# A change to a kernel

A Trainium2 kernel in raw Bass. Each change is traced through the code before it is run; then its result is given, and at the end why.

## The inputs

The reference program's inputs, by name, type and shape:

~~~text
x: float32 [8192, 128]
adj: float32 [8192, 8192]
L0_gnn_weight: float32 [128, 128]
L1_gnn_W_msg: float32 [128, 128]
L1_gnn_b_msg: float32 [128]
L1_gnn_W_ih: float32 [384, 128]
L1_gnn_W_hh: float32 [384, 128]
L1_gnn_b_ih: float32 [384]
L1_gnn_b_hh: float32 [384]
~~~

## The kernel

This version passes the check below. Parts that the changes do not touch are left out, as marked.

~~~python
import concourse.bass as bass
from concourse import mybir
from contextlib import ExitStack
def gnn_resnorm_kernel(nc, adj_blocks, x_t, x, w0, wmsg_t, b_msg, wih_t, whh_t, b_ih, b_hh, out):
    f32, f32r = mybir.dt.float32, mybir.dt.float32r
    ALU, ACT = mybir.AluOpType, mybir.ActivationFunctionType
    D = 128
    N = x.shape[0]
    W = 512
    NT = N // W
    KC = W // 128
    LN_EPS, DEG_EPS = 1e-5, 1e-6
    NP, NU, WP = N // 1024, 32, 1024
    BAND = (0, 2)
    LATE = 3
    SELF_PANELS = 2
# ... lines 17 to 22 left out
    def stage_products(P):
        return [(R, j) for R in range(P, NP) for j in range(4 * P - 4, 4 * P)] if P else []
# ... lines 25 to 31 left out
        body = [t for _, _, t in mixed]
        cut = min(len(body), 14 if P else 24)
        return body[:cut] + kept + body[cut:] + tail
    T1 = [t for P in range(NP) for t in stage_units(P)]
    NT1 = len(T1)
    at1 = {t: n for n, t in enumerate(T1)}
    row_ends = {P: max(n for n, t in enumerate(T1) if t[0] == P) for P in range(NP)}
    before_degrees = {P: stage_products(P)[:max(0, len(stage_products(P)) - LATE)] for P in range(NP)}
    after_degrees = {P: stage_products(P)[len(before_degrees[P]):] for P in range(NP)}
    burst = {P: ([(P - 1, j) for j in range(4 * P, 4 * P + 4)] if P - 1 in BAND else []) +
                [(P, j) for j in range(4 * P, 4 * P + 4)] for P in range(NP)}
    products = []
    for P in range(NP):
        products += before_degrees[P] + after_degrees[P] + burst[P]
    product_no = {t: n + 1 for n, t in enumerate(products)}
    group_of, groups = {}, []
    for t in products:
        if not groups or groups[-1][0] != t[0]:
            groups.append((t[0], []))
        groups[-1][1].append(t)
# ... lines 52 to 59 stand in the diff
        stage_of += [P] * len(stage_units(P))
    xt_after = {stage_first[P] + len(stage_units(P)) // 2: P + 1 for P in range(NP - 1)}
    xt_after[2] = 0
# ... lines 63 to 71 stand in the diff
    at_pe, at_sum, xt_next, to_fold = 0, 0, None, None
    while at_pe < len(pe_work) or at_sum < NT1:
        ready = []
        if xt_next is not None:
            if xt_next == 0 or xt_next - 1 in supported:
                ready.append((max(now["sp"], supported.get(xt_next - 1, 0) + REUSE), 3, "xt", xt_next))
        elif len(slot_of1) < NT1:
            frees = []
            for s in range(15):
                m = holder.get(s)
                if m is None:
                    frees.append((0.0, s))
                elif m in summed and (T1[m] in multiplied or not early_unit(*T1[m])):
                    frees.append((max(summed[m], multiplied.get(T1[m], 0)) + REUSE, s))
            if frees:
                t, s = min(frees)
                ready.append((max(now["sp"], t), 3, "load", s))
        if at_pe < len(pe_work):
            kind, of = pe_work[at_pe]
            if kind == "product":
                g = group_of[of]
                needs = [landed.get(at1[of])] + [left.get(g - 2)] * (g >= 2 and groups[g][1][0] == of)
            else:
                needs = [{"support": xt_there, "degrees": folded, "features": featured}[kind].get(of)]
            if None not in needs:
                ready.append((max([now["pe"]] + needs), 2, kind, of))
        if to_fold is not None:
            ready.append((now["dve"], -1, "fold", to_fold))
        elif at_sum in landed:
            ready.append((max(now["dve"], landed[at_sum]), 1, "sum", at_sum))
        begin, _, kind, of = min(ready)
        at_pe += kind in ("product", "degrees", "features", "support")
        if kind == "load":
            n = len(slot_of1)
            slot_of1.append(of)
            before1.append(holder.get(of))
            holder[of] = n
            now["sp"] = begin + 1
            landed[n] = now["sp"] + LANDS
            xt_next = xt_after.get(n)
        elif kind == "xt":
            now["sp"] = begin + 0.5
# ... lines 114 to 120 stand in the diff
        elif kind == "degrees":
            now["pe"] = begin + DEGREES
            featured[of] = now["pe"] + FEATURE
        elif kind == "features":
            now["pe"] = begin
        elif kind == "support":
            now["pe"] = supported[of] = begin + SUPPORT
        elif kind == "sum":
            P = stage_of[of]
            now["dve"] = begin + (SUM_FIRST if of == own_first[P] else SUM if T1[of][0] == P else
                                  SUM / 2 if T1[of][1] == 0 else SUM_LOW)
            summed[of] = now["dve"]
            at_sum += 1
# ... lines 134 to 140 stand in the diff
    place = dict(zip(sorted(freed_at, key=lambda s: freed_at[s]), first_needed))
    slot_of1 = [place[s] for s in slot_of1]
    held = {place[s]: n for s, n in holder.items()}
    count, loads1 = {s: 0 for s in range(15)}, []
    for s in slot_of1:
        count[s] += 1
        loads1.append(count[s])
    whole = [i for i in range(NT) if all(early(i, k) for k in range(NT))]
    rows2 = [i for i in range(NT - 1, -1, -1) if i not in whole]
    rows3 = [10, 2, 12, 0, 11, 1, 14, 7, 3, 4, 15, 6, 8, 5, 9, 13]
    T2 = [(i, k) for i in rows2 for k in range(NT - 1, -1, -1) if not early(i, k)]
    N2 = len(T2)
    end2 = {i: max(n for n, t in enumerate(T2) if t[0] == i) for i in rows2}
    start2 = {i: min(n for n, t in enumerate(T2) if t[0] == i) for i in rows2}
    T2 += [(i, k) for i in rows3 for k in range(NT - 1, -1, -1) if early(i, k)]
    NN = len(T2)
    end3 = {i: max(n for n in range(N2, NN) if T2[n][0] == i) for i in rows3}
    start3 = {i: min(n for n in range(N2, NN) if T2[n][0] == i) for i in rows3}
    gru_at, g = {}, -100
    for i in rows3:
        g = max(end3[i], g + 9)
        gru_at[i] = g
    last_row, G, HW = rows3[-1], NT - 1, W // 2
# ... lines 164 to 171 left out
    def half(h):
        return slice(h * HW, (h + 1) * HW)
# ... lines 174 to 188 left out
    NHI = 3
# ... lines 190 to 192 left out
    with ctx:
        def sb(name, shape, dt=f32, at=ctx):
            return at.enter_context(nc.sbuf_tensor(name, shape, dt))
# ... lines 196 to 198 left out
        with ExitStack() as s:
            kept = sb("kept", [128, 8, KC * W], at=s)
        x1s = sb("x1s", [128, N // 128, 2, D], f32r)
        with ExitStack() as s:
            pool3 = sb("pool3", [128, 3, KC * W], at=s)
        hi = sb("hi", [128, NHI, KC, W], f32r)
        with ExitStack() as s:
            feat0 = sb("feat0", [128, N // 128, D], at=s)
        tall = sb("tall", [128, W])
        xin = sb("xin", [128, 2, KC, D])
        with ExitStack() as s:
            more = sb("more", [128, 2, KC * W], at=s)
        more_lo = sb("more_lo", [128, 2, KC, W], f32r)
# ... lines 212 to 214 left out
        x1th = sb("x1th", [128, W], f32r)
        with ExitStack() as s:
            msgt = sb("msgt", [128, W], at=s)
        msgl = sb("msgl", [128, W], f32r)
        rz = sb("rz", [128, KC, 2, D])
        with ExitStack() as s:
            ring = sb("ring", [128, 4, KC * W], at=s)
        lo = sb("lo", [128, 4, KC, W], f32r)
        with ExitStack() as s:
            colsum = sb("colsum", [128, 2, WP], at=s)
            xt = sb("xt", [128, WP], at=s)
# ... lines 226 to 229 left out
        x1tl = sb("x1tl", [128, W], f32r)
        msgh = sb("msgh", [128, W], f32r)
# ... lines 232 to 235 left out
        csum = y[:, :, :, :].rearrange("p a c d -> p (a c d)")
        def row_sums(R):
            return feat0[:, R * WP // 128:(R + 1) * WP // 128, :].rearrange("p c d -> p (c d)")
# ... lines 239 to 242 left out
        dege = sb("dege", [128, WP // 128])
        dinv = sb("dinv", [128, N // 128])
        mhalf = sb("mhalf", [128, WP // 128])
        eps_ln = sb("eps_ln", [128, KC, 1])
        ones = sb("ones", [128, 1])
        ident = sb("ident", [128, 128])
        w0_s = sb("w0_s", [128, D])
        wmsg_s = sb("wmsg_s", [128, D])
        wih_s = sb("wih_s", [128, 3 * D])
        bias4 = sb("bias4", [128, 4, D])
        with ExitStack() as s:
            whh_s = sb("whh_s", [128, 3 * D], at=s)
        whhl_s = sb("whhl_s", [128, 3 * D], f32r)
        bmsg_s = sb("bmsg_s", [128, 1])
        bih_s = sb("bih_s", [128, 3])
        bhh_s = sb("bhh_s", [128, 3])
        brz = sb("brz", [128, 2])
        weights = [(wmsg_s[:, :], wmsg_t), (wih_s[:, :], wih_t), (whh_s[:, :], whh_t)]
        biases = [(bih_s[:, :], b_ih), (bhh_s[:, :], b_hh), (bmsg_s[:, :], b_msg)]
        NW = len(weights)
# ... lines 263 to 274 stand in the diff
            if s < 12:
                return kept[:, s - 4]
            if s < 15:
                return pool3[:, s - 12]
            return more[:, s - 15]
        def raw(s):
            return slot(s).rearrange("p (c r) -> p c r", c=KC)
        def unit(s):
            return slot(s).rearrange("p (u r) -> p u r", u=2)
        def group_bank(g, h):
            return bank[(g + len(groups)) % 2 * 2 + h]
        def low(n):
            s = slot_of2[n]
            return lo[:, s] if s < 4 else more_lo[:, s - 15]
        slot_in = [sem(f"slot_in{s}") for s in range(17)]
        xt_in = sem("xt_in")
        xin_in = [sem(f"xin_in{s}") for s in range(2)]
        stored = [sem(f"stored{s}") for s in range(2)]
        w0_in, biases_in, weights_in = sem("w0_in"), sem("biases_in"), sem("weights_in")
        consts, zeroed = sem("consts"), sem("zeroed")
        fold_done, brz_ready = sem("fold_done"), sem("brz_ready")
        sum_done, csum_ready, deg_done, deg_ready, dinv_ready = (
            sem("sum_done"), sem("csum_ready"), sem("deg_done"), sem("deg_ready"), sem("dinv_ready"))
        supp_done, feat0_ready, prod_done, evicted, seeded, half_done, last_out = (
            sem("supp_done"), sem("feat0_ready"), sem("prod_done"), sem("evicted"), sem("seeded"),
# ... lines 300 to 310 left out
        w_hi_ready, w_split, diag_ready, bias_done, bias_ready = (
            sem("w_hi_ready"), sem("w_split"), sem("diag_ready"), sem("bias_done"), sem("bias_ready"))
# ... lines 313 to 325 left out
        def _(sp):
            def load(s, i, k):
                P, Q, rows = i // 2, k // 2, (i % 2) * W
                for h in range(2):
                    src = adj_blocks[P * 8 + (P - Q) % 8, 2 * (k % 2) + h, :, :, rows:rows + W]
                    sp.dma_start(raw(s)[:, 2 * h:2 * h + 2, :], src).then_inc(slot_in[s], 16)
            def load_xt(P):
                if P:
                    sp.wait_ge(supp_done, P)
                sp.dma_start(xt[:, :], x_t[:, P * WP:(P + 1) * WP]).then_inc(xt_in, 16)
# ... lines 336 to 339 left out
            for n, (P, j) in enumerate(T1):
                if before1[n] is not None:
                    slot_free1(before1[n])
                s = slot_of1[n]
                sp.dma_start(unit(s), adj_blocks[P * NP + (P - j // 4) % NP, j % 4]).then_inc(slot_in[s], 16)
                if n in xt_after:
                    load_xt(xt_after[n])
            for n, (i, k) in enumerate(T2):
                s = slot_of2[n]
                if before2[n] is not None:
                    sp.wait_ge(tile_done, before2[n] + 1)
                elif s in held:
                    slot_free1(held[s])
                else:
                    sp.wait_ge(lo_ready, N2)
                load(s, i, k)
            for h in range(2):
                c = last_row * KC + 2 * h
                sp.wait_ge(out_ready, G + 1 + h)
                sp.dma_start(out_rows[:, c:c + 2, :], y[:, G % 2, 2 * h:2 * h + 2, :]).then_inc(last_stored, 16)
            sp.wait_ge(last_stored, 32)
        @block.tensor
# ... lines 362 to 380 stand in the diff
                if begins and g >= NP:
# ... lines 382 to 403 stand in the diff
            support(0)
            pe.wait_ge(diag_ready, 2)
            pe.matmul(bank[6][:, :], y[:, 1, 0, :], y[:, 0, :, :].rearrange("p q d -> p (q d)"), start=True, stop=True)\
              .then_inc(bias_done, 1)
            def half_product(P, j, h):
                n, g = at1[(P, j)], group_of[(P, j)]
                if h == 1:
                    pe.wait_ge(slot_in[slot_of1[n]], loads1[n] * 16)
                for u in range(2):
                    mm = pe.matmul(group_bank(g, h)[:, :], feat0[:, j * 2 + u, :],
                                   unit(slot_of1[n])[:, u, h * W:(h + 1) * W], start=False,
                                   stop=j == 4 * P + 3 and u == 1, skip_group_check=True)
                if h == 0:
                    mm.then_inc(prod_done, 1)
                elif j == 4 * P + 3:
                    mm.then_inc(half_done, 1)
            for P in range(NP):
# ... lines 421 to 435 stand in the diff
            def layer(n, stationary, acc, start, stop):
                for c in range(KC):
                    fh, fl = stationary(c)
                    ah, al = hi[:, n % NHI, c, :], low(n)[:, c, :]
                    pe.matmul(acc[:, :], fh, ah, start=start and c == 0, stop=False, skip_group_check=True)
                    pe.matmul(acc[:, :], fh, al, start=False, stop=False, skip_group_check=True)
                    mm = pe.matmul(acc[:, :], fl, ah, start=False, stop=stop and c == KC - 1, skip_group_check=True)
                    if c == 1 and n >= N2:
                        mm.then_inc(half_tile, 1)
                return mm
            def layer0(n):
                i, k = T2[n]
                j = rows2.index(i)
                pe.wait_ge(lo_ready, n + 1)
                if n == start2[i] and j < 2:
                    group_left(pe, len(groups) - 2)
                if n == start2[i] and j >= 2:
                    pe.wait_ge(tall_ready, j - 1)
                layer(n, lambda c: (f0[:, n % 2, c, 0, :], f0[:, n % 2, c, 1, :]), acc0[j % 2],
                      n == start2[i], n == end2[i]).then_inc(first_done, 1)
            def layer1(n):
                i, k = T2[n]
                if n >= N2:
                    j = len(rows2) + rows3.index(i)
                    begin, stop = n == start3[i], n == end3[i]
                    pe.wait_ge(lo_ready, n + 1)
                else:
# ... lines 463 to 469 stand in the diff
                    pe.wait_ge(agg_ready, j - len(rows2) - 1)
                pe.wait_ge(x1_whole, norm_no[k] + 1)
                layer(n, lambda c: (x1s[:, k * KC + c, 0, :], x1s[:, k * KC + c, 1, :]), acc1[j % 2],
                      begin, stop).then_inc(tile_done, 1)
            def turn(i):
                q = norm_no[i]
                if i in whole:
                    pe.wait_ge(last_out, q + 1)
                else:
                    pe.wait_ge(tall_ready, rows2.index(i) + 1)
                if q >= 2:
                    pe.wait_ge(y_ready, q - 1)
                for c in range(KC):
                    of = part[:, i * W + c * 128:i * W + (c + 1) * 128] if i in whole else tall[:, c * 128:(c + 1) * 128]
                    mm = pe.transpose(tr[q % 2][:, c * D:(c + 1) * D], of, ident[:, :])
                mm.then_inc(turned, 1)
            def x1t_step(i):
                g = gru_no[i]
                pe.wait_ge(xsum_ready, g + 1)
                if g:
                    pe.wait_ge(x1t_split, g)
                for c in range(KC):
                    mm = pe.transpose(p_x[:, c * 128:(c + 1) * 128], xin[:, g % 2, c, :], ident[:, :])
                mm.then_inc(x1t_done, 1)
            def message(out, of):
                pe.matmul(out, wmsgh_s[:, :], msgh[:, of], start=True, stop=False, skip_group_check=True)
                pe.matmul(out, wmsgh_s[:, :], msgl[:, of], start=False, stop=False, skip_group_check=True)
                pe.matmul(out, wmsgl_s[:, :], msgh[:, of], start=False, stop=True, skip_group_check=True).then_inc(msg_done, 1)
            def msg_step(i):
# ... lines 499 to 502 left out
                message(p_msg[:, :], slice(0, W))
            def gates(c, cols, xh, xl, wh, wl, stop):
                of = slice(c * 128, (c + 1) * 128)
                pe.matmul(quad[:, c, cols], xh[:, of], wh[:, :], start=False, stop=False, skip_group_check=True)
                pe.matmul(quad[:, c, cols], xl[:, of], wh[:, :], start=False, stop=False, skip_group_check=True)
                return pe.matmul(quad[:, c, cols], xh[:, of], wl[:, :], start=False, stop=stop, skip_group_check=True)
            def h_step(i):
# ... lines 510 to 513 left out
                for c in range(KC):
                    pe.wait_ge(gates_seeded, KC * g + c + 1)
                    mm = gates(c, g_hidden, x1th, x1tl, whhh_s, whhl_s, False)
                mm.then_inc(h_done, 1)
            def gates_step(i):
                g = gru_no[i]
                pe.wait_ge(msg_split, g + 1)
                for c in range(KC):
                    mm = gates(c, g_input, msgh, msgl, wihh_s, wihl_s, True)
                mm.then_inc(gates_done, 1)
            def last_tile(n, h):
# ... lines 525 to 528 left out
                for c in range(KC):
                    ah, al = hi[:, n % NHI, c, half(h)], low(n)[:, c, half(h)]
                    fh, fl = x1s[:, k * KC + c, 0, :], x1s[:, k * KC + c, 1, :]
                    pe.matmul(acc[:, half(h)], fh, ah, start=h == 1 and n == NN - 2 and c == 0, stop=False,
                              skip_group_check=True)
                    pe.matmul(acc[:, half(h)], fh, al, start=False, stop=False, skip_group_check=True)
                    mm = pe.matmul(acc[:, half(h)], fl, ah, start=False, stop=n == NN - 1 and c == KC - 1,
                                   skip_group_check=True)
                if n == NN - 1:
                    mm.then_inc(halves_done, 1)
# ... lines 539 to 550 left out
            def last_gates(h):
                pe.wait_ge(msg_split, G + 1 + h)
                for c in (2 * h, 2 * h + 1):
                    mm = gates(c, g_input, msgh, msgl, wihh_s, wihl_s, True)
                mm.then_inc(gates_done, 1)
            turn(whole[1])
            for R, j in burst[last][2:]:
# ... lines 558 to 580 left out
                if i is not None:
                    gates_step(i)
                if n == NN - 4:
                    x1t_step(last_row)
            last_tile(NN - 2, 0)
            last_tile(NN - 1, 0)
            last_h(0)
            last_msg(0)
            last_h(1)
            last_tile(NN - 2, 1)
            last_gates(0)
            last_tile(NN - 1, 1)
            last_msg(1)
            last_gates(1)
        @block.scalar
        def _(act):
            act.dma_start(w0_s[:, :], w0).then_inc(w0_in, 16)
            for dst, src in biases:
                act.dma_start(dst, src).then_inc(biases_in, 16)
            act.wait_ge(bias_done, 1)
# ... lines 601 to 614 stand in the diff
                    return
                R = groups[g][0]
                act.wait_ge(prod_done, product_no[t])
                for h in range(2):
                    i = 2 * R + h
                    ins = act.activation(part[:, i * W:(i + 1) * W], group_bank(g, h)[:, :], ACT.Copy)
                ins.then_inc(evicted, 1)
                if NP <= g + 2 < len(groups):
                    seed(g + 2)
            def seed(g):
                R = groups[g][0]
                act.wait_ge(evicted, g - 1)
                for h in range(2):
                    i = 2 * R + h
                    ins = act.activation(group_bank(g, h)[:, :], part[:, i * W:(i + 1) * W], ACT.Copy)
                ins.then_inc(seeded, 1)
            def hi_tile(n):
                act.wait_ge(slot_in[slot_of2[n]], loads2[n] * 16)
                if n < NHI:
                    act.wait_ge(sum_done, held[12 + n] + 1)
                    if early_unit(*T1[held[12 + n]]):
                        act.wait_ge(prod_done, product_no[T1[held[12 + n]]])
                elif n < N2 + NHI:
                    act.wait_ge(tile_done, n - NHI + 1)
                else:
                    act.wait_ge(half_tile, n - NHI - N2 + 1)
                    act.activation(hi[:, n % NHI, 0:2], raw(slot_of2[n])[:, 0:2], ACT.Copy)
                    act.wait_ge(tile_done, n - NHI + 1)
                    act.activation(hi[:, n % NHI, 2:4], raw(slot_of2[n])[:, 2:4], ACT.Copy).then_inc(hi_ready, 1)
                    return
                ins = act.activation(hi[:, n % NHI], raw(slot_of2[n]), ACT.Copy)
                if n >= N2:
                    ins.then_inc(hi_ready, 1)
            def hi_f0(n):
# ... lines 649 to 655 stand in the diff
                        .then_inc(hi_ready, 1)
            def x1_hi(i):
                q = norm_no[i]
                act.wait_ge(x1_ready, q + 1)
                act.activation(x1s[:, i * KC:(i + 1) * KC, 0, :], y[:, q % 2], ACT.Copy).then_inc(x1_hi_ready, 1)
            def spill(i):
                j = rows2.index(i)
                act.wait_ge(tile_done, end2[i] + 1)
                act.wait_ge(tall_ready, j + 1)
                act.activation(part[:, i * W:(i + 1) * W], acc1[j % 2][:, :], ACT.Copy).then_inc(spilled, 1)
            def split_weights():
                act.wait_ge(weights_in, NW * 16)
                act.activation(wihh_s[:, 0:D], wih_s[:, 2 * D:3 * D], ACT.Copy)
                act.activation(wihh_s[:, D:2 * D], wih_s[:, 0:D], ACT.Copy)
                act.activation(wihh_s[:, 2 * D:3 * D], wih_s[:, D:2 * D], ACT.Copy, scale=-1.0)
                act.activation(whhh_s[:, 0:D], whh_s[:, 0:D], ACT.Copy)
                act.activation(whhh_s[:, D:2 * D], whh_s[:, D:2 * D], ACT.Copy, scale=-1.0)
                act.activation(whhh_s[:, 2 * D:3 * D], whh_s[:, 2 * D:3 * D], ACT.Copy).then_inc(w_hi_ready, 1)
            def x1t_step(i):
                g = gru_no[i]
# ... lines 676 to 678 left out
                act.activation(x1th[:, :], p_x[:, :], ACT.Copy).then_inc(x1t_ready, 1)
            def seed_gates(i, c):
                g = gru_no[i]
                if g == 0:
                    act.wait_ge(y_ready, NT)
                    act.wait_ge(bias_ready, 1)
                else:
                    act.wait_ge(npre_ready, g)
                act.activation(quad[:, c, :], bias4[:, :, :].rearrange("p q d -> p (q d)"), ACT.Copy).then_inc(gates_seeded, 1)
            def split_message_weights():
                act.wait_ge(y_ready, NT)
                act.activation(wmsgh_s[:, :], wmsg_s[:, :], ACT.Copy).then_inc(wmsg_hi, 1)
            def agg_step(i):
# ... lines 692 to 695 left out
                act.activation(msgh[:, :], tall[:, :], ACT.Copy).then_inc(agg_hi, 1)
            def last_agg(h):
                act.wait_ge(agg_ready, G + 1 + h)
                act.wait_ge(gates_done, G)
                act.activation(msgh[:, half(h)], tall[:, half(h)], ACT.Copy).then_inc(agg_hi, 1)
            def msg_step(i):
                g = gru_no[i]
                act.wait_ge(msg_done, g + 1)
                act.activation(msgt[:, :], p_msg[:, :], ACT.Relu, bias=bmsg_s[:, 0:1]).then_inc(msg_ready, 1)
                act.activation(msgh[:, :], p_msg[:, :], ACT.Relu, bias=bmsg_s[:, 0:1]).then_inc(msg_ready, 1)
# ... lines 706 to 711 left out
            def last_relu(h):
                act.wait_ge(msg_done, G + 1 + h)
                act.activation(msgt[:, half(h)], last_msg_bank[h][:, half(0)], ACT.Relu, bias=bmsg_s[:, 0:1])\
                   .then_inc(msg_ready, 1)
                act.activation(msgh[:, half(h)], last_msg_bank[h][:, half(0)], ACT.Relu, bias=bmsg_s[:, 0:1])\
                   .then_inc(msg_ready, 1)
            def last_rz(h):
                own = slice(2 * h, 2 * h + 2)
# ... lines 720 to 722 left out
            def last_n(h):
                own = slice(2 * h, 2 * h + 2)
                act.wait_ge(npre_ready, G + 1 + h)
                act.activation(gn[:, own, :], gn[:, own, :], ACT.Tanh).then_inc(n_ready, 1)
            for P in range(NP):
                for t in before_degrees[P]:
                    leave(t)
                feature(P)
                for t in after_degrees[P] + burst[P]:
# ... lines 732 to 785 left out
        def _(dve):
            dve.memset(ones[:, :], 1.0).then_inc(zeroed, 1)
            dve.memset(mhalf[:, :], -0.5).then_inc(zeroed, 1)
            dve.memset(eps_ln[:, :, :], LN_EPS).then_inc(zeroed, 1)
            dve.wait_ge(biases_in, 48)
            dve.wait_ge(consts, 2)
            dve.tensor_tensor(brz[:, 0:1], bih_s[:, 0:1], bhh_s[:, 0:1], ALU.add)
            dve.scalar_tensor_tensor(brz[:, 1:2], bih_s[:, 1:2], -1.0, bhh_s[:, 1:2], ALU.mult, ALU.subtract)\
               .then_inc(brz_ready, 1)
            dve.memset(y[:, 1, 0, :], 1.0).then_inc(diag_ready, 1)
            dve.wait_ge(brz_ready, 1)
            for q, b in enumerate((bih_s[:, 2:3], brz[:, 0:1], brz[:, 1:2], bhh_s[:, 2:3])):
                ins = dve.tensor_scalar(y[:, 0, q, :], ident[:, :], b, 1.0, ALU.mult, ALU.mult)
            ins.then_inc(diag_ready, 1)
            def flat(tile):
                return tile.rearrange("p c r -> p (c r)")
            cs = flat(colsum[:, :, :])
            folds = 0
            for P in range(NP):
                own = [t for t in stage_units(P) if t[0] == P]
                for R, j in stage_units(P):
                    n = at1[(R, j)]
                    of = unit(slot_of1[n])
                    if n:
                        dve.wait_ge(sum_done, n)
# ... lines 811 to 817 stand in the diff
                            dve.tensor_tensor(colsum[:, 0, :], row_sums(P), of[:, 0, :], ALU.add)
                            dve.tensor_copy(colsum[:, 1, :], of[:, 1, :]).then_inc(sum_done, 1)
                    elif R == P:
                        dve.tensor_tensor(cs, cs, slot(slot_of1[n]), ALU.add).then_inc(sum_done, 1)
                    elif j == 0:
                        dve.tensor_tensor(row_sums(R), of[:, 0, :], of[:, 1, :], ALU.add).then_inc(sum_done, 1)
                    else:
                        dve.tensor_tensor(row_sums(R), row_sums(R), of[:, 0, :], ALU.add).then_inc(fold_done, 1)
                        folds += 1
                        dve.wait_ge(fold_done, folds)
                        dve.tensor_tensor(row_sums(R), row_sums(R), of[:, 1, :], ALU.add).then_inc(sum_done, 1)
# ... lines 829 to 838 stand in the diff
                ins = dve.tensor_tensor(flat(low(n)), flat(raw(slot_of2[n])), flat(hi[:, n % NHI]).bitcast(f32),
                                        ALU.subtract)
                if n < N2:
                    ins = dve.tensor_tensor(f0[:, n % 2, :, 1, :], feat0[:, k * KC:(k + 1) * KC, :],
                                            f0[:, n % 2, :, 0, :].bitcast(f32), ALU.subtract)
                ins.then_inc(lo_ready, 1)
            def norm_stats(at, src):
                for c in range(KC):
                    ins = dve.bn_stats(stats[:, at % 2, c, :], src(c))
                ins.then_inc(stats_ready, 1)
                dve.wait_ge(stats_ready, at + 1)
                for c in range(KC):
                    ins = dve.bn_aggr(mv[:, at % 2, c, :], stats[:, at % 2, c, :])
                ins.then_inc(var_ready, 1)
            def normalize(at, src, dst):
                dve.wait_ge(rstd_ready, at + 1)
                for c in range(KC):
                    ins = dve.tensor_scalar(dst(c), src(c), mv[:, at % 2, c, 0:1], rstd[:, at % 2, c, :],
                                            ALU.subtract, ALU.mult)
                return ins
            def tall_step(i):
# ... lines 860 to 863 left out
                dve.tensor_tensor(tall[:, :], part[:, i * W:(i + 1) * W], acc0[j % 2][:, :], ALU.add)\
                   .then_inc(tall_ready, 1)
            def own_step(i):
                q = norm_no[i]
                dve.wait_ge(xin_in[q % 2], (q // 2) * 16 + 16)
                for c in range(KC):
                    ins = dve.scalar_tensor_tensor(xin[:, q % 2, c, :], feat0[:, i * KC + c, :],
                                                   dinv[:, i * KC + c:i * KC + c + 1], xin[:, q % 2, c, :],
                                                   ALU.mult, ALU.add)
                ins.then_inc(own_ready, 1)
            def row_step(i):
                q = norm_no[i]
                dve.wait_ge(turned, q + 1)
                if i // 2 < SELF_PANELS:
# ... lines 878 to 880 left out
                for c in range(KC):
                    ins = dve.scalar_tensor_tensor(y[:, q % 2, c, :], tr[q % 2][:, c * D:(c + 1) * D],
                                                   dinv[:, i * KC + c:i * KC + c + 1], xin[:, q % 2, c, :],
                                                   ALU.mult, ALU.add)
                ins.then_inc(y_ready, 1)
# ... lines 886 to 895 left out
            def agg_step(i):
# ... lines 897 to 901 left out
                if i in whole:
                    ins = dve.tensor_copy(tall[:, :], acc[:, :])
                else:
                    dve.wait_ge(spilled, rows2.index(i) + 1)
                    ins = dve.tensor_tensor(tall[:, :], part[:, i * W:(i + 1) * W], acc[:, :], ALU.add)
                ins.then_inc(agg_ready, 1)
# ... lines 908 to 939 left out
            def npre_step(i):
# ... lines 941 to 946 left out
                dve.tensor_tensor(gn[:, :, :], gn[:, :, :], g_in, ALU.add).then_inc(npre_ready, 1)
            def u_step(i):
# ... lines 949 to 952 left out
                dve.scalar_tensor_tensor(newt[:, :, :], rz[:, :, 1, :], -2.0, xin[:, g % 2], ALU.add, ALU.mult)\
# ... lines 954 to 970 left out
            def half_out(h):
# ... lines 972 to 976 left out
                rows = part[:, (2 * groups[g][0] + h) * W:(2 * groups[g][0] + h + 1) * W]
                dve.tensor_copy(rows, group_bank(g, h)[:, :]).then_inc(last_out, 1)
            def last_sum():
# ... lines 980 to 983 left out
                dve.tensor_tensor(tall[:, half(0)], part[:, i * W:i * W + HW], acc[:, half(0)], ALU.add).then_inc(agg_ready, 1)
                dve.tensor_tensor(tall[:, half(1)], part[:, i * W + HW:(i + 1) * W], acc[:, half(1)], ALU.add)\
                   .then_inc(half_sum, 1)
            def last_sum2():
                dve.wait_ge(halves_done, 2)
                dve.wait_ge(half_sum, 1)
                dve.tensor_tensor(tall[:, half(1)], tall[:, half(1)], acc1[(len(rows2) + G + 1) % 2][:, half(1)], ALU.add)\
# ... lines 991 to 995 left out
            def last_npre(h):
                own = slice(2 * h, 2 * h + 2)
# ... lines 998 to 1001 left out
                dve.tensor_tensor(gn[:, own, :], gn[:, own, :], g_in[:, own, :], ALU.add).then_inc(npre_ready, 1)
                dve.wait_ge(out_ready, G)
                dve.scalar_tensor_tensor(newt[:, own, :], rz[:, own, 1, :], -2.0, xin[:, G % 2, own, :], ALU.add, ALU.mult)\
                   .then_inc(u_done, 1)
            def last_newt(h):
                own = slice(2 * h, 2 * h + 2)
# ... lines 1008 to 1012 left out
            def last_norm(h):
                at = NT + G
                dve.wait_ge(new_ready, G + 1 + h)
                for c in (2 * h, 2 * h + 1):
                    ins = dve.bn_stats(stats[:, at % 2, c, :], newt[:, c, :])
                ins.then_inc(stats_ready, 1)
                dve.wait_ge(stats_ready, at + 1 + h)
                for c in (2 * h, 2 * h + 1):
                    ins = dve.bn_aggr(mv[:, at % 2, c, :], stats[:, at % 2, c, :])
                ins.then_inc(var_ready, 1)
                dve.wait_ge(rstd_ready, at + 1 + h)
                dve.wait_ge(stored[G % 2], (G // 2) * 16)
                for c in (2 * h, 2 * h + 1):
                    ins = dve.tensor_scalar(y[:, G % 2, c, :], newt[:, c, :], mv[:, at % 2, c, 0:1], rstd[:, at % 2, c, :],
                                            ALU.subtract, ALU.mult)
                ins.then_inc(out_ready, 1)
# ... lines 1029 to 1041 left out
            for n in range(2, NN):
                split_lo(n)
                i = normed_row(n, 2)
                if i is not None:
                    tall_step(i)
                    if i // 2 >= SELF_PANELS:
# ... lines 1048 to 1088 left out
                if i is not None:
                    out_step(i)
            last_sum()
            last_agg_lo(0)
            out_step(rows3[-2])
            last_lo(0)
            last_npre(0)
            last_sum2()
            last_newt(0)
            last_agg_lo(1)
            last_lo(1)
            last_norm(0)
            last_npre(1)
            last_newt(1)
            last_norm(1)
        @block.gpsimd
        def _(pool):
            pool.memset(ident[:, :], 0.0).then_inc(consts, 1)
            pool.wait_ge(consts, 1)
            pool.affine_select(out=ident[:, :], in_=ident[:, :], compare_op=ALU.not_equal, fill=1.0,
# ... lines 1109 to 1117 stand in the diff
                    pool.wait_ge(prod_done, product_no[(NP - 1, 5)])
                else:
                    pool.wait_ge(y_ready, q - 1)
                pool.dma_start(xin[:, q % 2], x_rows[:, i * KC:(i + 1) * KC, :]).then_inc(xin_in[q % 2], 16)
            def deviation(at):
                pool.wait_ge(var_ready, at + 1)
                pool.tensor_tensor(var[:, at % 2], mv[:, at % 2, :, 1:2], eps_ln[:, :, :], ALU.add).then_inc(veps_ready, 1)
                pool.wait_ge(veps_ready, at + 1)
                pool.tensor_tensor(rstd[:, at % 2], var[:, at % 2], mhalf[:, 0:KC].rearrange("p (c o) -> p c o", o=1), ALU.pow)\
                    .then_inc(rstd_ready, 1)
            load_rows(0)
            load_rows(1)
            for q in range(NT):
                deviation(q)
                if q + 2 < NT:
                    load_rows(q + 2)
            def xsum(g):
                i = rows3[g]
                if g < 2:
# ... lines 1137 to 1140 left out
                pool.tensor_tensor(xin[:, g % 2], x1s[:, i * KC:(i + 1) * KC, 0, :].bitcast(f32),
                                   x1s[:, i * KC:(i + 1) * KC, 1, :].bitcast(f32), ALU.add).then_inc(xsum_ready, 1)
# ... lines 1143 to 1150 left out
            for h in range(2):
                at, own = NT + G, slice(2 * h, 2 * h + 2)
                pool.wait_ge(var_ready, at + 1 + h)
                pool.tensor_tensor(var[:, at % 2, own], mv[:, at % 2, own, 1:2], eps_ln[:, own, :], ALU.add).then_inc(veps_ready, 1)
                pool.wait_ge(veps_ready, at + 1 + h)
                pool.tensor_tensor(rstd[:, at % 2, own], var[:, at % 2, own],
                                   mhalf[:, 0:2].rearrange("p (c o) -> p c o", o=1), ALU.pow).then_inc(rstd_ready, 1)
            pool.wait_ge(stored[0], NT // 2 * 16)
            pool.wait_ge(stored[1], (NT // 2 - 1) * 16)
def kernel(x, adj, L0_gnn_weight, L1_gnn_W_msg, L1_gnn_b_msg, L1_gnn_W_ih, L1_gnn_W_hh, L1_gnn_b_ih, L1_gnn_b_hh):
# ... lines 1161 to 1163 left out
    W, NP, D = 1024, 8, 128
    a = np.asarray(adj).reshape(NP, W, NP, 4, 2, 128).transpose(0, 2, 3, 5, 4, 1)
    blocks = np.empty((NP * NP, 4, 128, 2, W), a.dtype)
    for P in range(NP):
        for k in range(NP):
            blocks[P * NP + k] = a[P, (P - k) % NP]
# ... lines 1170 to 1185 left out
    out = nc.dram_tensor("out", (NP * W, D), mybir.dt.float32, kind="ExternalOutput").ap()
    gnn_resnorm_kernel(nc, **aps, out=out)
    return run_bass_kernel_spmd(nc, [arrays], core_ids=[0]).results[0]["out"]
~~~

## The check

Each version is built for the chip and then run in the instruction-level simulator with its race detector on. The run must end, and the outputs must be finite and agree with the reference within bounds. A version can fail by a data race, a semaphore race, a deadlock, NaN or inf, wrong values, a read of memory that it has not written, or a refusal by the build. The simulator fills memory that was never written with NaN and refuses most reads of bytes that still belong to an earlier tile.

## Change 1, to the kernel above

~~~diff
--- before.py
+++ after.py
@@ -52,8 +52,8 @@
         group_of[t] = len(groups) - 1
     assert sorted(R for R, _ in groups[:NP]) == list(range(NP))
     LANDS, REUSE = 0.93, 0.6
-    SUM, SUM_LOW, SUM_FIRST, FOLD = 0.92, 1.0, 0.8, 0.5
-    PRODUCT, SELF, DEGREES, SUPPORT, FEATURE, EVICT = 1.38, 0.72, 0.68, 0.72, 1.9, 1.1
+    SUM, SUM_LOW, SUM_FIRST, FOLD, FOLD_HALF = 0.92, 1.0, 0.8, 0.6, 0.35
+    PRODUCT, SELF, DEGREES, SUPPORT, FEATURE, EVICT = 1.38, 0.72, 0.74, 0.72, 1.0, 1.1
     stage_first, stage_of = {}, []
     for P in range(NP):
         stage_first[P] = len(stage_of)
@@ -63,9 +63,8 @@
     own_first = {P: min(n for n in range(NT1) if stage_of[n] == P and T1[n][0] == P) for P in range(NP)}
     pe_work = [("support", 0)]
     for P in range(NP):
-        pe_work += [("product", t) for t in before_degrees[P]] + [("degrees", P)]
-        pe_work += [("product", t) for t in after_degrees[P]] + [("features", P)]
-        pe_work += [("support", P + 1)] * (P + 1 < NP) + [("product", t) for t in burst[P]]
+        pe_work += [("product", t) for t in before_degrees[P]] + [("degrees", P)] + [("support", P + 1)] * (P + 1 < NP)
+        pe_work += [("product", t) for t in after_degrees[P]] + [("features", P)] + [("product", t) for t in burst[P]]
     landed, summed, multiplied, left, folded, featured, xt_there, supported = {}, {}, {}, {}, {}, {}, {}, {}
     holder, slot_of1, before1 = {}, [], []
     now = {"sp": 0.8, "pe": 0.0, "dve": 0.0}
@@ -114,7 +113,7 @@
             xt_there[of] = now["sp"] + LANDS
             xt_next = None
         elif kind == "product":
-            now["pe"] = multiplied[of] = begin + PRODUCT + (SELF if of[1] == 4 * of[0] and of[0] < SELF_PANELS else 0)
+            now["pe"] = multiplied[of] = begin + PRODUCT + (SELF if of[1] == 4 * of[0] + 3 and of[0] < SELF_PANELS else 0)
             g = group_of[of]
             if groups[g][1][-1] == of:
                 left[g] = now["pe"] + EVICT
@@ -134,7 +133,7 @@
             if row_ends[T1[of][0]] == of:
                 to_fold = T1[of][0]
         else:
-            now["dve"] = folded[of] = begin + FOLD
+            now["dve"], folded[of] = begin + FOLD, begin + FOLD_HALF
             to_fold = None
     freed_at = {s: max(summed[m], multiplied.get(T1[m], 0)) for s, m in holder.items()}
     first_needed = [0, 12, 1, 13, 2, 14, 11, 3, 10, 9, 8, 7, 6, 5, 4]
@@ -263,12 +262,14 @@
         quad = ctx.enter_context(nc.psum_tensor("quad", [128, KC, W], f32))
         bank = [quad[:, c, :] for c in range(KC)]
         bank += [ctx.enter_context(nc.psum_tensor(f"bank{i}", [128, W], f32)) for i in range(KC, 8)]
-        p_supp, p_deg = (bank[4], bank[5]), bank[7]
+        p_supp = ((bank[4], bank[5]), (bank[6], bank[7]))
         acc0, acc1, tr = (bank[0], bank[1]), (bank[6], bank[7]), (bank[4], bank[5])
         p_x, p_msg = bank[4], bank[5]
         g_in, g_rz, g_hn = quad[:, :, 0:D], quad[:, :, D:3 * D], quad[:, :, 3 * D:4 * D]
         g_hidden, g_input = slice(D, 4 * D), slice(0, 3 * D)
         last_msg_bank = (bank[5], bank[4])
+        def deg(P, h):
+            return p_supp[(P + 1) % 2][h][:, 0:KC]
         def slot(s):
             if s < 4:
                 return ring[:, s]
@@ -362,19 +363,21 @@
         def _(pe):
             def support(P):
                 pe.wait_ge(xt_in, P * 16 + 16)
+                if P == 1:
+                    pe.wait_ge(bias_ready, 1)
                 if P:
-                    pe.wait_ge(feat0_ready, P)
+                    pe.wait_ge(deg_ready, 2 * P)
                 for c in range(WP // 128):
-                    mm = pe.matmul(p_supp[c // KC][:, (c % KC) * D:(c % KC + 1) * D], xt[:, c * 128:(c + 1) * 128],
+                    mm = pe.matmul(p_supp[P % 2][c // KC][:, (c % KC) * D:(c % KC + 1) * D], xt[:, c * 128:(c + 1) * 128],
                                    w0_s[:, :], start=True, stop=True)
                 mm.then_inc(supp_done, 1)
             def degrees(P):
-                pe.wait_ge(csum_ready, P + 1)
-                if P:
-                    pe.wait_ge(deg_ready, P)
-                for b in range(WP // 128):
-                    mm = pe.matmul(p_deg[:, b:b + 1], csum[:, b * 128:(b + 1) * 128], ones[:, :], start=True, stop=True)
-                mm.then_inc(deg_done, 1)
+                for h in range(2):
+                    pe.wait_ge(csum_ready, 2 * P + 1 + h)
+                    for b in range(KC):
+                        mm = pe.matmul(deg(P, h)[:, b:b + 1], csum[:, h * W + b * 128:h * W + (b + 1) * 128],
+                                       ones[:, :], start=True, stop=True)
+                    mm.then_inc(deg_done, 1)
             def product(P, j):
                 n, g = at1[(P, j)], group_of[(P, j)]
                 begins, ends = groups[g][1][0] == (P, j), groups[g][1][-1] == (P, j)
@@ -382,22 +385,21 @@
                     pe.wait_ge(seeded, g - NP + 1)
                 elif begins and g >= 2:
                     group_left(pe, g - 2)
-                self_term = j == 4 * P and P < SELF_PANELS
+                self_term = j == 4 * P + 3 and P < SELF_PANELS
                 if self_term:
-                    add_self(P, g, begins)
+                    add_self(P, g)
                 pe.wait_ge(slot_in[slot_of1[n]], loads1[n] * 16)
                 for u in range(2):
                     for h in range(2):
                         mm = pe.matmul(group_bank(g, h)[:, :], feat0[:, j * 2 + u, :],
                                        unit(slot_of1[n])[:, u, h * W:(h + 1) * W],
-                                       start=begins and g < NP and u == 0 and not self_term,
+                                       start=begins and g < NP and u == 0,
                                        stop=ends and u == 1, skip_group_check=True)
                 mm.then_inc(prod_done, 1)
-            def add_self(P, g, begins):
+            def add_self(P, g):
                 for c in range(WP // 128):
                     pe.matmul(group_bank(g, c // KC)[:, c % KC * 128:(c % KC + 1) * 128],
-                              feat0[:, P * WP // 128 + c, :], ident[:, :],
-                              start=begins and g < NP and c % KC == 0, stop=False, skip_group_check=True)
+                              feat0[:, P * WP // 128 + c, :], ident[:, :], start=False, stop=False, skip_group_check=True)
             pe.wait_ge(consts, 2)
             pe.wait_ge(zeroed, 3)
             pe.wait_ge(w0_in, 16)
@@ -421,15 +423,17 @@
                 for R, j in before_degrees[P]:
                     product(R, j)
                 degrees(P)
+                if P + 1 < NP:
+                    support(P + 1)
                 for R, j in after_degrees[P]:
                     product(R, j)
-                pe.wait_ge(feat0_ready, P + 1)
                 if P + 1 < NP:
-                    support(P + 1)
                     for R, j in burst[P]:
+                        pe.wait_ge(feat0_ready, 2 * P + 1 + (j % 4) // 2)
                         product(R, j)
             last = NP - 1
             for R, j in burst[last]:
+                pe.wait_ge(feat0_ready, 2 * last + 1 + (j % 4) // 2)
                 half_product(R, j, 1)
             for R, j in burst[last][:2]:
                 half_product(R, j, 0)
@@ -463,7 +467,7 @@
                     j = rows2.index(i)
                     begin, stop = n == start2[i], n == end2[i]
                 if begin and j == 1:
-                    pe.wait_ge(deg_ready, NP)
+                    pe.wait_ge(deg_ready, 2 * NP)
                 if begin and 2 <= j < len(rows2) + 2:
                     pe.wait_ge(spilled, j - 1)
                 if begin and j >= len(rows2) + 2:
@@ -601,14 +605,17 @@
             act.activation(bias4[:, :, :].rearrange("p q d -> p (q d)"), bank[6][:, :], ACT.Copy).then_inc(bias_ready, 1)
             def feature(P):
                 t0 = P * WP // 128
-                act.wait_ge(deg_done, P + 1)
-                act.activation(dege[:, :], p_deg[:, 0:WP // 128], ACT.Copy, bias=DEG_EPS).then_inc(deg_ready, 1)
+                for h in range(2):
+                    act.wait_ge(deg_done, 2 * P + 1 + h)
+                    act.activation(dege[:, h * KC:(h + 1) * KC], deg(P, h), ACT.Copy, bias=DEG_EPS).then_inc(deg_ready, 1)
                 act.wait_ge(supp_done, P + 1)
-                act.wait_ge(dinv_ready, P + 1)
-                for c in range(WP // 128):
-                    ins = act.activation(feat0[:, t0 + c, :], p_supp[c // KC][:, (c % KC) * D:(c % KC + 1) * D], ACT.Copy,
-                                         scale=dinv[:, t0 + c:t0 + c + 1])
-                ins.then_inc(feat0_ready, 1)
+                for h in range(2):
+                    act.wait_ge(dinv_ready, 2 * P + 1 + h)
+                    for c in range(KC):
+                        t = t0 + h * KC + c
+                        ins = act.activation(feat0[:, t, :], p_supp[P % 2][h][:, c * D:(c + 1) * D], ACT.Copy,
+                                             scale=dinv[:, t:t + 1])
+                    ins.then_inc(feat0_ready, 1)
             def leave(t):
                 g = group_of[t]
                 if groups[g][1][-1] != t or g == len(groups) - 1:
@@ -649,7 +656,7 @@
                 i, k = T2[n]
                 if n < N2:
                     if n == 0:
-                        act.wait_ge(feat0_ready, NP)
+                        act.wait_ge(feat0_ready, 2 * NP)
                     if n >= 2:
                         act.wait_ge(first_done, n - 1)
                     act.activation(f0[:, n % 2, :, 0, :], feat0[:, k * KC:(k + 1) * KC, :], ACT.Copy)\
@@ -811,7 +818,7 @@
                     dve.wait_ge(slot_in[slot_of1[n]], loads1[n] * 16)
                     if (R, j) == own[0]:
                         if P:
-                            dve.wait_ge(csum_ready, P)
+                            dve.wait_ge(csum_ready, 2 * P)
                         if P < 2:
                             dve.tensor_copy(cs, slot(slot_of1[n])).then_inc(sum_done, 1)
                         else:
@@ -829,10 +836,13 @@
                     if n == row_ends[P]:
                         dve.wait_ge(sum_done, n + 1)
                         if P:
-                            dve.wait_ge(deg_done, P)
+                            dve.wait_ge(deg_done, 2 * P)
                         else:
                             dve.wait_ge(bias_done, 1)
-                        dve.tensor_tensor(csum, colsum[:, 0, :], colsum[:, 1, :], ALU.add).then_inc(csum_ready, 1)
+                        for h in range(2):
+                            rows = slice(h * W, (h + 1) * W)
+                            dve.tensor_tensor(csum[:, rows], colsum[:, 0, rows], colsum[:, 1, rows], ALU.add)\
+                               .then_inc(csum_ready, 1)
             def split_lo(n):
                 i, k = T2[n]
                 dve.wait_ge(hi_ready, n + 1)
@@ -1109,9 +1119,11 @@
                                base=0, pattern=[[-1, 128]], channel_multiplier=1).then_inc(consts, 1)
             pool.wait_ge(zeroed, 3)
             for P in range(NP):
-                t0 = P * WP // 128
-                pool.wait_ge(deg_ready, P + 1)
-                pool.tensor_tensor(dinv[:, t0:t0 + WP // 128], dege[:, :], mhalf[:, :], ALU.pow).then_inc(dinv_ready, 1)
+                for h in range(2):
+                    t0 = P * WP // 128 + h * KC
+                    pool.wait_ge(deg_ready, 2 * P + 1 + h)
+                    pool.tensor_tensor(dinv[:, t0:t0 + KC], dege[:, h * KC:(h + 1) * KC], mhalf[:, 0:KC], ALU.pow)\
+                        .then_inc(dinv_ready, 1)
             def load_rows(q):
                 i = norm_rows[q]
                 if q < 2:
~~~

### Trace

1. The diff, in order.
- Planner: new costs, half folds, `support(P+1)` after `degrees(P)`, self term on j = 4P+3. These change slot tables only.
- PSUM: `p_supp` becomes pairs (4,5) and (6,7). `p_deg` (bank 7) is replaced by `deg(P, h)`, columns 0:4 of pair (P+1)%2.
- `support`: waits `bias_ready` 1 at P = 1 and `deg_ready` 2P.
- `degrees`: two halves, each `csum_ready` to `deg_done`.
- `product` and `add_self`: self term moves to j = 4P+3 with start=False.
- Main PE loop: `support(P+1)` earlier, `feat0_ready` waits per burst product.
- `layer1`: `deg_ready` 16. ACT `feature`: halves. `hi_f0`: 16. DVE: doubled counts, halved fold. Pool: `dinv` in halves.

2. Planner. Does the new PE order leave a cycle? `pe_work` lists before_degrees, degrees, support(P+1), after_degrees, features, burst. The real loop issues the same order. Slots are chosen only from units already summed and multiplied in that order, and a load that has not landed holds its product back. `load_xt(P+1)` waits `supp_done` P+1, which support(P) gives earlier. The plan reaches its end only if such an order exists, so no cycle appears.

3. Counts. `deg_done`, `deg_ready`, `dinv_ready`, `csum_ready` and `feat0_ready` each rise by 2 per panel, 16 at the end.
- P = 0: degrees waits csum 1, 2; ACT waits deg_done 1, 2; Pool waits deg_ready 1, 2; ACT waits dinv_ready 1, 2; feat0_ready reaches 2.
- P = 3: the values are 7, 8.
- P = 7: 15, 16.
- DVE's reuse waits `csum_ready, 2 * P` and `deg_done, 2 * P` equal all earlier halves. Each semaphore keeps a single incrementing engine. The counts agree.

4. Halves of feat0. Does product (R, j) read a chunk that is not ready? It reads chunks 2j and 2j+1. For j = 4P and 4P+1 these are local chunks 0 to 3, half 0, and the wait is 2P+1. For j = 4P+2 and 4P+3 they are chunks 4 to 7, and the wait is 2P+2. burst[1] begins with (0,4), waiting 3, which is right. In the last panel `half_product(.., 1)` waits 15 or 16 first, and the second pass follows it. This closes.

5. Self term. `add_self` reads all eight chunks of P in {0, 1}. At (P, 4P+3) the burst loop has waited 2P+2. For (0,3) the group began at (0,0), whose u = 0 matmuls start both half banks; (1,7) belongs to a seeded group, entered with start=False. The Trainium skill page on PSUM says matmuls without `first_mm` accumulate where the bit is set. The group's earlier products have set every column, so the identity terms add.

6. `dege` and `dinv`. Does ACT rewrite `dege` before Pool reads it? feature(P-1) waited `dinv_ready` 2P before its feat0 writes, so panel P's copies follow Pool's reads. Pool touches SBUF only, and ACT may read PSUM. Operand widths are [128, 4] on both sides: `mhalf[:, 0:KC]`, `dege[:, h*KC:...]`. These are legal.

7. Bank reuse for P >= 1. degrees(P) writes pair (P+1)%2, which feature(P-1) read. For P = 1 that is pair 0, holding support(0). burst[0] includes (0,3), which waits `feat0_ready` 2, so the reads are over. For P = 4 burst[3] waits 8. support(P+1) overwrites the degree columns after `deg_ready` 2P+2, both `dege` copies. Half 1 writes bank 5 or 7 while ACT reads bank 4 or 6, so those two use different banks. All later panels are ordered.

8. Bank reuse for P = 0. `deg(0, 0)` is `p_supp[1][0][:, 0:KC]`, bank 6 columns 0:4. Bank 6 also receives the bias matmul, `pe.matmul(bank[6][:, :], y[:, 1, 0, :], ...).then_inc(bias_done, 1)`, and ACT reads all of it: `act.wait_ge(bias_done, 1)`, then `act.activation(bias4..., bank[6][:, :], ACT.Copy).then_inc(bias_ready, 1)`. Before the change degrees used bank 7, and bank 6 was left alone here. Is the new write ordered after ACT's read?
- PE order is support(0), bias matmul, then the P = 0 trip. before_degrees[0] is empty, since stage_products(0) is []. support(0) takes neither the `bias_ready` wait nor the `deg_ready` wait.
- degrees(0) waits only `csum_ready` 1.
- DVE raises that after slot_in, sum_done and `dve.wait_ge(bias_done, 1)`. bias_done is raised by the PE matmul and says that bank 6 was written, not that ACT read it.
- No product has run, so SP's slot waits that can precede this have no ACT eviction behind them; the ACT-issued `w0` and bias DMAs precede ACT's wait on bias_done.
- The `bias_ready` wait sits in support(1), after degrees(0) in PE program order, so it guards bank 6 one step too late.
No printed chain runs from the bias4 copy to the first degree matmul. The same bank is read by ACT and written by PE, and the skill page on PSUM calls such simultaneous access an error. In time the copy probably finishes many loads before csum exists, so the values would likely be right, but no semaphore orders the pair.

9. Hand-over to later layers. acc1[0] is bank 6 and acc1[1] is bank 7; feature(7) reads both, and PE has waited `feat0_ready` 16 in burst[7] before layer work. `tr` (banks 4, 5) had degrees(7) in columns 0:4. ACT's copies precede the dinv and feat0 halves of panel 7, which PE has waited for. These close. The bodies of `slot_free1` and lines 336 to 339 are left out; nothing printed suggests that they depend on bias_ready.

10. `csum` halves alias `y`. Panel 0's write waits bias_done, so the bias matmul has read y; later writes wait for both deg_done increments. This closes.

11. Weighing. Counts, indices and seeding hold. The one open place is bank 6 between the bias4 copy and degrees(0), unordered on every schedule although far apart in time. A detector that follows ordering would be expected to report it as a data race; one that compares only overlapping times might let it pass.

Verdict before the run: it fails with a data race (chance of passing: 24 in 100).

### Result

The version failed with a data race.

~~~text
PsumBankConflict: PSUM bank conflict (core 0): PE WRITE(bank6) and the earlier Activation READ(bank6) both use PSUM bank 6, partitions 0-31, and nothing orders them: the earlier instruction is Activation instruction #5 and engine PE is only synchronized with Activation instructions through #0.
Prior Instruction I-8160 : ACT Activation wait:S[bias_done]>=1 out=[dt.float32@bias4_set:[[512, 128], [1, 512]]] in=[dt.float32@bank6_set:[[512, 128], [1, 512]], 0, 1, 0] func=ActivationFunctionType.Copy  update:S[bias_ready]++1
Current Instruction I-1495 :  PE Matmult wait:S[csum_ready]>=1 out=[dt.float32@bank6_set:[[512, 128], [1, 1]]] in=[dt.float32@ones_set:[[1, 128], [1, 1]], dt.float32@y_set:[[1024, 128], [1, 128]]] start_tensor_calc=True stop_tensor_calc=True tile_size=(128, 128) tile_position=(0, 0) 
~~~

## Trying a fix

Step 8 found it: I-8160 is the `bias4` copy reading bank6, and I-1495, waiting `csum_ready` 1, is the first matmul of `degrees(0)`. The `bias_ready` wait in `support(1)` comes too late; PE needs it before `deg(0, 0)` is written, so it moves into `degrees`.

~~~diff
--- before.py
+++ after.py
@@ -364,6 +364,4 @@
             def support(P):
                 pe.wait_ge(xt_in, P * 16 + 16)
-                if P == 1:
-                    pe.wait_ge(bias_ready, 1)
                 if P:
                     pe.wait_ge(deg_ready, 2 * P)
@@ -373,4 +371,6 @@
                 mm.then_inc(supp_done, 1)
             def degrees(P):
+                if P == 0:
+                    pe.wait_ge(bias_ready, 1)
                 for h in range(2):
                     pe.wait_ge(csum_ready, 2 * P + 1 + h)
~~~

`bias_ready` is raised once, by the copy itself, so PE writes bank 6 only after ACT has read it, and `support(1)` follows in PE order. No cycle arises: ACT needs only `bias_done`, which PE raises before `degrees(0)`. The doubled counts and the later bank hand-overs recount correctly. The remaining risk is a second fault in left-out lines or in the slot plan with its earlier `support`, which the first message may have hidden. Chance of passing: 86 in 100.

The patched version passed the check.

The run confirms that the moved wait cures the race; not run on a chip. `degrees(0)` now cannot start before the `bias4` copy ends, and no part of the change is lost. The forecast's "PE writes bank 6 only after ACT has read it" holds from `degrees(0)` on: the bias matmul writes it earlier. A wait for `bias_ready` in place of `bias_done` on DVE, before panel 0's `csum`, would also serve.

## Why change 1 failed

A completion count orders the instruction that raises it and what that instruction was itself ordered after: the writer's count says nothing of a reader on another engine that runs after the write. Before the change no such wait was needed on PE, since degrees used `bank[7]` and supports banks 4 and 5.

The Trainium skill's PSUM page says that two engines on one bank and quadrant at once raise an error, with wrong data likely. Whether this pair would meet on a chip was not run.

The trace in hindsight. The verdict before the run was right, and step 8 decided it; the run of the patched version bears it out.

Step 6 is loose: "feature(P-1) waited `dinv_ready` 2P before its feat0 writes". The first half's writes wait 2P-1; the second half's wait 2P. Both precede panel P's `dege` copies, so its conclusion holds.

Step 2 says slots come "only from units already summed and multiplied"; the code also frees a summed unit that is `not early_unit`.

Steps 8 and 9 leaned on left-out lines such as `slot_free1`. For step 8 the message settles it, since it says that nothing orders the pair. For step 9 the patched version, with the same counts, seeding, halves and aliasing, settles the doubt for the simulator only.

To carry over. When a change moves a result into a PSUM bank that earlier setup work used, find that bank's last reader and check that the first new write is ordered after that read, for example by its engine's own wait on the reader's semaphore or through another engine that has waited on it. The earlier writer's semaphore alone does not give that order, and a wait issued after the new write comes too late.
